# A change to a kernel

A Trainium2 kernel in raw Bass. Each change is traced through the code before it is run; then its result is given, and at the end why.

## The kernel

This version passes the check below. Parts that the changes do not touch are left out, as marked.

~~~python
import concourse.bass as bass
from concourse import mybir
from concourse.alu_op_type import AluOpType as ALU
from contextlib import ExitStack
F32 = mybir.dt.float32
BF16 = mybir.dt.bfloat16
I32 = mybir.dt.int32
ACT = mybir.ActivationFunctionType
AX = mybir.AxisListType
P = 128
KEY_BIAS = 0x10000000
FIELD = 0x1FFF
CHUNK_W, CHUNK_ROW_BITS = 1024, 10
ROUTE_W, ROUTE_ROW_BITS = 2048, 11
# ... lines 15 to 36 left out
CHUNK_STEPS, CHUNK_IN = sort_plan(CHUNK_ROW_BITS)
ROUTE_STEPS, ROUTE_IN = sort_plan(ROUTE_ROW_BITS)
TURN_OF = {name: [s[1] for s in steps if s[0] == "turn"] for name, steps in (("chunk", CHUNK_STEPS), ("route", ROUTE_STEPS))}
def gnn_ffn_kernel(nc, x, src, dst, gnn_W, gnn_b, W_gat, att_src, att_dst, b_gat, ln_gamma, ln_beta,
                   W1, b1, W2, b2, edge_index, out):
    N, D = x.shape
    E1 = src.shape[0]
    E2 = edge_index.shape[1]
    EXP, _, HID = W1.shape
# ... lines 46 to 48 left out
    KC = D // P
    FC = HID // P
    NB = -(-N // P)
    NBP = NB + 1
    TAIL = N - (NB - 1) * P
    CHUNKS = 2
    E1_P, E1_W = 125, E1 // 125
    C_W = E1_W // CHUNKS
    C_E = E1_P * C_W
# ... lines 58 to 71 stand in the diff
    GITERS = TG // (GG * GQ)
    CHT = 4
    CH = CHT * P
# ... lines 75 to 77 left out
    with ctx:
        dram = lambda n, s, d=F32: nc.dram_tensor(n, s, d, kind="Internal").ap()
        pairs_d = dram("pairs_d", (CHUNKS * P * CHUNK_W, 2))
        keys2_d = dram("keys2_d", (P * ROUTE_W,), I32)
# ... lines 82 to 87 left out
        def sb(name, shape, dt=F32):
            return ctx.enter_context(nc.sbuf_tensor(name, shape, dt))
# ... lines 90 to 94 left out
        chunkbuf = [big[:, o:o + CHUNK_W], big[:, o + CHUNK_W:o + 2 * CHUNK_W]]
        routebuf = [big[:, o:o + ROUTE_W], big[:, o + ROUTE_W:o + 2 * ROUTE_W]]
        block_over = big[:, o:o + C_STEPS]
# ... lines 98 to 102 left out
        key2 = big[:, o:o + TG + 1].bitcast(I32)
        mark_tmp = big[:, o + TG + 1:o + TG + 1 + MARKS].bitcast(I32)
        o += 2 * CHUNK_W
        rows_raw = big[0:E1_P, o:o + E1_W].bitcast(I32)
        cols_raw = big[0:E1_P, o + E1_W:o + 2 * E1_W].bitcast(I32)
        o += 2 * E1_W
        dig_hi, dig_lo = big[:, o:o + HCOLS], big[:, o + HCOLS:o + 2 * HCOLS]
        o += 2 * HCOLS
        block_base = big[:, o:o + STEPS]
# ... lines 112 to 117 left out
        onehot = mid[:, :].rearrange("p (r t c) -> p r t c", r=RING, t=WIN)
        junk = sb("junk", [P, C_W], BF16)
# ... lines 120 to 128 left out
        node_iota = sb("node_iota", [P, 64])
        idx_slot = sb("idx_slot", [P, RING, WIN, 2])
        ident = sb("ident", [P, P])
        iota_c = sb("iota_c", [P, P])
        tri = sb("tri", [P, P])
        ones = sb("ones", [P, P])
        iota_i = sb("iota_i", [P, 8], I32)
        bits = sb("bits", [P, 8], I32)
        sign = sb("sign", [P, 8])
# ... lines 138 to 144 stand in the diff
        step_tab = late[0:1, 0:2 * STEPS].bitcast(I32).rearrange("p (a k) -> p a k", a=2)
        small_row = late[0:1, 2 * STEPS:2 * STEPS + C_STEPS]
        xc = late[:, 0:CHT * KC * P].rearrange("p (n c) -> p n c", n=CHT)
        table = late[:, CHT * KC * P:].rearrange("p (n f) -> p n f", f=ROW)
# ... lines 149 to 155 stand in the diff
        gat_ring = sb("gat_ring", [P, GG, GQ, ROW])
        gat_slot = sb("gat_slot", [P, GG, GQ], I32)
        stats = sb("stats", [P, NBP, 6])
        mv = sb("mv", [P, NBP, 2])
        std = sb("std", [P, NBP])
        rstd = sb("rstd", [P, NBP])
        nmr = sb("nmr", [P, NBP])
# ... lines 163 to 176 left out
        carry_r = weights[0:HEADS, (HEADS + 1) * TG:(HEADS + 1) * TG + 4 * P].rearrange("p (a c) -> p a c", a=2)
# ... lines 178 to 180 left out
        spill_lo = mid[:, 0:P]
        spill_hi = mid[:, P:P + NB * NS]
        last_node = sb("last_node", [P, 2])
# ... lines 184 to 190 stand in the diff
        def s(name):
            if name not in S:
                S[name] = sem(name)
            return S[name]
        raw_in, x_in, w_in, w2_in = s("raw_in"), s("x_in"), s("w_in"), s("w2_in")
        raw2_in = s("raw2_in")
# ... lines 197 to 202 stand in the diff
                                                           s("h_done"), s("h_copied"))
        h_stored = [s("h_stored0"), s("h_stored1")]
        sums_ready, count_done, steps_ready, steps_done, tab_ready = (
            s("sums_ready"), s("count_done"), s("steps_ready"), s("steps_done"), s("tab_ready"))
        pairs_ready, pairs_stored = s("pairs_ready"), s("pairs_stored")
        idx_in = [s(f"idx_in{j}") for j in range(RING)]
        rows_in = [s(f"rows_in{j}") for j in range(RING)]
        onehot_ready, step_done, step_added = s("onehot_ready"), s("step_done"), s("step_added")
        digit_ready, digit_done = s("digit_ready"), s("digit_done")
        keys2_ready, keys2_stored, keys2_in = s("keys2_ready"), s("keys2_stored"), s("keys2_in")
        hist_copied, hist_summed = s("hist_copied"), s("hist_summed")
# ... lines 214 to 245 left out
        rank = [big[:, o2 + q * NB:o2 + (q + 1) * NB] for q in range(EXP)]
        o2 += EXP * NB
# ... lines 248 to 257 stand in the diff
            sp.dma_start(rows_raw, src.rearrange("(p t) -> p t", p=E1_P)).then_inc(raw_in, 16)
            sp.dma_start(cols_raw, dst.rearrange("(p t) -> p t", p=E1_P)).then_inc(raw_in, 16)
            sp.wait_ge(consts, 1)
            n3 = nodes.rearrange("p (n c) -> p n c", c=D)
# ... lines 262 to 269 left out
            for q, a in enumerate((att_src, att_dst)):
                sp.dma_start(att[:, q, :], a.rearrange("(o h) e -> o (h e)", o=1).to_broadcast([P, FEAT])).then_inc(w2_in, 16)
            for q, a in enumerate((b_gat, ln_gamma, ln_beta)):
                sp.dma_start(gpar[:, q, :], a.rearrange("(o f) -> o f", o=1).to_broadcast([P, FEAT])).then_inc(w2_in, 16)
# ... lines 274 to 289 left out
            def load_step(i, j, first):
                if not first:
                    sp.wait_ge(step_done, i * RING + j + 1 - RING)
                at = sp.value_load(step_tab[0:1, 0, bass.ds(i * RING + j, 1)], min_val=0, max_val=CHUNKS * P * CHUNK_W - G)
                sp.dma_start(idx_slot[:, j, :, :], pairs_d[bass.ds(at, G), :].rearrange("(p t) w -> p t w", p=P)).then_inc(idx_in[j], 16)
# ... lines 295 to 306 left out
            def store_xT(u, par):
                sp.wait_ge(xT2_ready, u + 1)
                sp.dma_start(xT_d[:, bass.ds(2 * u, 2), :], xT[:, par, :].rearrange("p (t c) -> p t c", t=2)).then_inc(xT_stored[par], 16)
# ... lines 310 to 317 left out
            def load_chunk(start, tiles):
                sp.dma_start(xc[:, 0:tiles, :], xT_d[:, bass.ds(start, tiles), :]).then_inc(xc_in, 16)
# ... lines 320 to 338 left out
            def load_final(n, j, rows):
                sp.dma_start(finy[0:rows, j, 0:EXP, :], y_d[bass.ds(n * P, rows), :, :]).then_inc(fin_in[j], 16)
                sp.dma_start(finy[0:rows, j, EXP, :], x1_d[bass.ds(n * P, rows), :]).then_inc(fin_in[j], 16)
            def store_final(n, j, rows):
                sp.wait_ge(fin_ready, n + 1)
                sp.dma_start(out[bass.ds(n * P, rows), :], fino[0:rows, j, :]).then_inc(fin_out[j], 16)
# ... lines 345 to 359 left out
        def _(pool):
            nc.gpsimd.memset(nodes[:, (NB - 1) * D:NBP * D], 0.0).then_inc(consts, 1)
            nc.gpsimd.memset(ident[:, :], 0.0).then_inc(consts, 1)
            nc.gpsimd.memset(tri[:, :], 1.0).then_inc(consts, 1)
            pool.wait_ge(consts, 3)
            nc.gpsimd.affine_select(out=ident[:, :], in_=ident[:, :], compare_op=ALU.not_equal, fill=1.0, base=0,
                                    pattern=[[-1, P]], channel_multiplier=1).then_inc(consts, 1)
            nc.gpsimd.affine_select(out=tri[:, :], in_=tri[:, :], compare_op=ALU.is_ge, fill=0.0, base=0,
                                    pattern=[[1, P]], channel_multiplier=-1).then_inc(consts, 1)
            nc.gpsimd.memset(ones[:, :], 1.0).then_inc(consts, 1)
            nc.gpsimd.memset(zero_bf[:, :], 0.0).then_inc(consts, 1)
# ... lines 371 to 378 stand in the diff
                           allow_small_or_imprecise_dtypes=True).then_inc(consts, 1)
            nc.gpsimd.iota(mark_iota[:, :], [[1, MARKS]], base=0, channel_multiplier=MARKS).then_inc(consts, 1)
            nc.gpsimd.iota(node_iota[:, :], [[P, 64]], base=0, channel_multiplier=1,
                           allow_small_or_imprecise_dtypes=True).then_inc(consts, 1)
            for t in range(2):
                pool.wait_ge(h_stored[t], 16 * (UNITS // 2 + 1 - t))
            def gather_step(i, j, first):
                pool.wait_ge(idx_in[j], 16 * i + 16)
                if not first:
                    pool.wait_ge(step_done, i * RING + j + 1 - RING)
                pool.sem_inc(gathers_begun, 1)
                for t in range(WIN):
                    nc.gpsimd.indirect_dma_start(
                        gathered[:, j, t, :], None, h_d[:, :],
                        bass.IndirectOffsetOnAxis(ap=idx_slot[:, j, t, 1:2].bitcast(I32), axis=0)).then_inc(rows_in[j], 16)
# ... lines 394 to 399 left out
            with pool.Fori(0, GITERS) as i:
                for g in range(GG):
                    pool.wait_ge(slot_ready, GG * i + g + 1)
                    pool.sem_inc(gathers_begun, 1)
                    for q in range(GQ):
                        nc.gpsimd.indirect_dma_start(
                            gat_ring[:, g, q, :], None, tab_d[:, :],
                            bass.IndirectOffsetOnAxis(ap=gat_slot[:, g, q:q + 1], axis=0)).then_inc(gat_in[g], 16)
            pool.wait_ge(edge_sums_stored, 16)
            for n in range(NB):
                nc.gpsimd.indirect_dma_start(
                    nsum[:, n, :], None, sums_d[:, :],
                    bass.IndirectOffsetOnAxis(ap=end_idx[:, n:n + 1], axis=0)).then_inc(node_sums_in, 16)
        @block.scalar
        def _(act):
            act.wait_ge(wt_turned, 1)
            nc.scalar.activation(wt.rearrange("p k c -> p (k c)"), bank(7), ACT.Copy).then_inc(wt_copied, 1)
# ... lines 417 to 419 left out
            def normalise(u, par, first):
                if not first:
                    act.wait_ge(xn_turned, u - 1)
                for t in range(2):
                    last = nc.scalar.activation(xn[:, par, t * D:(t + 1) * D], nodes[:, bass.ds((2 * u + t) * D, D)],
                                                ACT.Identity, scale=rstd[:, bass.ds(2 * u + t, 1)],
                                                bias=nmr[:, bass.ds(2 * u + t, 1)])
                last.then_inc(xn_ready, 1)
            def copy_xT(u, par, first):
# ... lines 429 to 431 left out
                nc.scalar.activation(xT[:, par, :], bank(4 + par), ACT.Copy).then_inc(xT_ready, 1)
            def copy_h(u, par, first):
# ... lines 434 to 436 left out
                nc.scalar.activation(hst[:, par, :], bank(6 + par), ACT.Copy).then_inc(h_copied, 1)
# ... lines 438 to 455 left out
            copy_xT(UNITS - 1, 0, False)
            copy_h(UNITS - 2, 1, False)
# ... lines 458 to 498 stand in the diff
                act.wait_ge(xn2_turned, u + 1)
                if not first:
                    act.wait_ge(g_done, u - 1)
                    act.wait_ge(xT_stored[par], 16 * (u - par) // 2 if isinstance(u, int) else 8 * (u - par))
                nc.scalar.activation(xT[:, par, :], bank(4 + par), ACT.Copy).then_inc(xT2_ready, 1)
# ... lines 504 to 509 left out
            def expert_chunk(i, tiles, first):
                for e in range(EXP):
                    for f in range(FC):
# ... lines 513 to 515 left out
                        nc.scalar.activation(hidden[:, e % 2, f, 0:tiles * P], bank(f % 2)[:, 0:tiles * P], ACT.Gelu,
                                             bias=b1s[:, e, f:f + 1]).then_inc(act_done, 1)
# ... lines 518 to 520 left out
                    nc.scalar.activation(yst[:, e % 2, 0:tiles, :].rearrange("p n c -> p (n c)"),
                                         ps[:, 1024:1024 + tiles * D], ACT.Copy).then_inc(y_copied, 1)
# ... lines 523 to 533 left out
        def _(pe):
            pe.wait_ge(consts, 4)
# ... lines 536 to 542 left out
            pe.wait_ge(consts, 6)
# ... lines 544 to 550 left out
            def multiply_h(u, par, first):
# ... lines 552 to 554 left out
                for t in range(2):
                    o = bank(6 + par)[:, t * D:(t + 1) * D]
                    for k in range(KC):
                        at = (t * KC + k) * P
# ... lines 559 to 568 left out
            with pe.Fori(2, UNITS // 2) as i:
                for par in range(2):
                    u = 2 * i + par
                    turn_x(u, par, xn_ready, xn_turned, False, xT_ready)
                    multiply_h(u - 1, 1 - par, False)
# ... lines 574 to 600 stand in the diff
            lay_steps(0)
            pe.wait_ge(consts, 7)
            nc.tensor.matmul(ps_hist, zero_bf[:, :], zero_bf[:, 0:64], start=True, stop=False)
            def step(i, j, first):
                pe.wait_ge(onehot_ready, i * RING + j + 1)
                pe.wait_ge(rows_in[j], 32 * i + 32)
                if not (first and j < PRING):
                    pe.wait_ge(step_added, i * RING + j + 1 - PRING)
                for t in range(WIN):
                    last = nc.tensor.matmul(ps_step[j % PRING], onehot[:, j, t, :], gathered[:, j, t, :],
                                            start=(t == 0), stop=(t == WIN - 1))
                last.then_inc(step_done, 1)
            def digits(i):
                for q in range(HQ):
                    pe.wait_ge(digit_ready, i * HQ + q + 1)
                    nc.tensor.matmul(ps_hist, oh_lo[:, q, :], oh_hi[:, q, :], start=False, stop=False).then_inc(digit_done, 1)
# ... lines 617 to 645 stand in the diff
                if not first:
                    pe.wait_ge(g_copied, u - 1)
                for t in range(2):
                    for k in range(KC):
                        at = (t * KC + k) * P
                        last = nc.tensor.matmul(bank(6 + par)[:, t * FEAT:(t + 1) * FEAT], xT[:, par, at:at + P], wg[:, k, :],
# ... lines 652 to 692 left out
            for r, (nf, at) in enumerate(((HEADS, 0), (HEADS, 0), (HEADS, 1))):
                pe.wait_ge(tails_ready, r + 1)
                nc.tensor.transpose(bank(4)[0:nf, 0:P], carry_t[:, 0:nf], ident[:, :])
                nc.tensor.transpose(bank(4)[0:nf, P:2 * P], carry_f[:, 0:nf], ident[:, :]).then_inc(tails_turned, 1)
                pe.wait_ge(carry_ready, r + 1)
                nc.tensor.transpose(bank(5)[:, 0:nf], carry_r[0:nf, 1, at:at + P], ident[0:nf, 0:nf]).then_inc(carry_turned, 1)
            pe.wait_ge(spill_ready, 1)
            for half, (a, b) in enumerate(SPILL_HALVES):
                last = nc.tensor.matmul(bank(6 + half)[:, 0:(b - a) * NS], spill_lo, spill_hi[:, a * NS:b * NS], start=True, stop=True)
            last.then_inc(spill_done, 1)
        @block.vector
        def _(dve):
            V = nc.vector
            n = [0]
            def done(ins):
# ... lines 708 to 714 stand in the diff
                frm, to = bufs[cur], bufs[1 - cur]
                if kind == "flip":
                    a, b = what
                    if b is None:
                        done(V.tensor_scalar(to, frm, sign[:, a:a + 1], None, ALU.mult))
                    else:
                        done(V.tensor_scalar(to, frm, sign[:, a:a + 1], sign[:, b:b + 1], ALU.mult, ALU.mult))
                elif kind == "pair":
                    d, mirror = what
                    f4 = frm.rearrange("p (b s d) -> p b s d", s=2, d=d)
                    t4 = to.rearrange("p (b s d) -> p b s d", s=2, d=d)
                    lo, hi, tlo, thi = f4[:, :, 0, :], f4[:, :, 1, :], t4[:, :, 0, :], t4[:, :, 1, :]
                    if mirror:
                        hi, thi = hi[:, :, ::-1], thi[:, :, ::-1]
# ... lines 729 to 744 stand in the diff
                dve.wait_ge(stats_in, call * NBP)
                for b in range(NBP):
                    last = V.bn_aggr(mv[:, b, :], stats[:, b, :])
                done(last)
# ... lines 749 to 755 stand in the diff
            V.tensor_scalar(sign[:, :], bits[:, :], -2.0, 1.0, ALU.mult, ALU.add)
            V.tensor_scalar_add(thr[:, :], thr[:, :], 0.5).then_inc(consts, 1)
            def chunk_keys(c):
                k0, k1 = chunkbuf[0].bitcast(I32), chunkbuf[1].bitcast(I32)
                cols = slice(c * C_W, (c + 1) * C_W)
                V.memset(k0, KEY_BIAS | 0x63FFE000)
                done(V.scalar_tensor_tensor(out=k1[0:E1_P, 0:C_W], in0=rows_raw[:, cols], scalar=13, in1=cols_raw[:, cols],
                                            op0=ALU.logical_shift_left, op1=ALU.bitwise_or))
                done(V.tensor_scalar(k0[0:E1_P, 0:C_W], k1[0:E1_P, 0:C_W], KEY_BIAS, None, ALU.bitwise_or))
            def chunk_pairs(c):
                srt, oth = chunkbuf[CHUNK_IN].bitcast(I32), chunkbuf[1 - CHUNK_IN].bitcast(I32)
                if c:
                    dve.wait_ge(pairs_stored, 16 * c)
                done(V.tensor_scalar(oth, srt, 13, FIELD, ALU.logical_shift_right, ALU.bitwise_and))
                V.tensor_copy(pairs[:, :, 0], oth)
                done(V.tensor_scalar(srt, srt, FIELD, None, ALU.bitwise_and))
                done(V.tensor_scalar_min(pairs_i[:, :, 1], srt, N - 1))
                dve.sem_inc(pairs_ready, 1)
            def lay_steps(c):
                dve.wait_ge(count_done, 2 * c + 1)
                done(V.tensor_scalar(small[0:NB, 0:2], ps_tab[0:NB, 0:2], -0.5, 0.5 * C_E, ALU.mult, ALU.add))
                done(V.tensor_tensor(small[0:NB, 2:3], small[0:NB, 1:2], small[0:NB, 0:1], ALU.subtract))
                done(V.tensor_scalar_add(small_i[0:NB, 0:1], small[0:NB, 2:3], float(G - 1)))
                done(V.tensor_scalar(small_i[0:NB, 1:2], small_i[0:NB, 0:1], G.bit_length() - 1, None, ALU.logical_shift_right))
                done(V.tensor_copy(small[0:NB, 3:4], small_i[0:NB, 1:2]))
                dve.sem_inc(steps_ready, 1)
                done(V.scalar_tensor_tensor(out=small[0:NB, 5:6], in0=small[0:NB, 3:4], scalar=-float(G), in1=small[0:NB, 2:3],
                                            op0=ALU.mult, op1=ALU.add))
                dve.wait_ge(count_done, 2 * c + 2)
# ... lines 785 to 796 stand in the diff
            for at, which in enumerate(CHUNK_STEPS):
                if at == 22:
# ... lines 799 to 803 left out
                                           op0=ALU.mult, op1=ALU.mult).then_inc(norm1_ready, 1)
                if at == 60:
# ... lines 806 to 815 stand in the diff
            def route_keys():
                s0 = routebuf[0].bitcast(I32)
                V.memset(s0, KEY_BIAS | 0x63FFDFFF)
                done(V.scalar_tensor_tensor(out=r_src, in0=r_dst, scalar=14, in1=r_src,
                                            op0=ALU.logical_shift_left, op1=ALU.bitwise_or))
                V.tensor_scalar(s0[:, 0:E2_W], r_src, KEY_BIAS | 0x2000, None, ALU.bitwise_or)
                dve.wait_ge(pairs_stored, 16 * CHUNKS)
                done(V.scalar_tensor_tensor(out=mark_tmp, in0=mark_iota[:, :], scalar=14, in1=mark_iota[:, :],
                                            op0=ALU.logical_shift_left, op1=ALU.bitwise_or))
                done(V.tensor_scalar(s0[:, E2_W:E2_W + MARKS], mark_tmp, KEY_BIAS, None, ALU.bitwise_or))
            def route_flags():
                dve.sem_inc(keys2_ready, 1)
                dve.wait_ge(keys2_in, 16)
                V.tensor_scalar(last_i[:, 0:1], key2[:, TG - 1:TG], 14 + 7, 63, ALU.logical_shift_right, ALU.bitwise_and)
                V.tensor_scalar(last_i[:, 1:2], key2[:, TG - 1:TG], 14, P - 1, ALU.logical_shift_right, ALU.bitwise_and)
                done(V.tensor_scalar(edge_idx[:, :], key2[:, 0:TG], FIELD, None, ALU.bitwise_and))
                V.tensor_copy(last_node[:, :], last_i[:, :])
                V.tensor_scalar_min(edge_idx[:, :], edge_idx[:, :], N - 1)
                done(V.tensor_scalar(key2, key2, 13, 1, ALU.logical_shift_right, ALU.bitwise_and))
                V.tensor_copy(inside[:, :], key2)
                done(V.tensor_scalar(starts[:, :], key2, -1.0, 1.0, ALU.mult, ALU.add))
            def spread(i, j, first):
# ... lines 838 to 905 stand in the diff
                if not first:
                    dve.wait_ge(xn2_turned, u - 1)
                for t in range(2):
                    last = V.tensor_scalar(xn[:, par, t * D:(t + 1) * D], nodes[:, bass.ds((2 * u + t) * D, D)],
                                           mv[:, bass.ds(2 * u + t, 1), 0:1].rearrange("p a b -> p (a b)"),
                                           rstd[:, bass.ds(2 * u + t, 1)], ALU.subtract, ALU.mult)
                last.then_inc(xn2_ready, 1)
            def copy_g(u, par):
                dve.wait_ge(g_done, u + 1)
                V.tensor_copy(table[:, bass.ds(2 * u, 2), 0:FEAT],
                              bank(6 + par)[:, 0:2 * FEAT].rearrange("p (t f) -> p t f", t=2)).then_inc(g_copied, 1)
# ... lines 917 to 940 left out
            dve.sem_inc(table_ready, 1)
            dve.wait_ge(x1_stored, 16)
            per = GG * GQ
            def fill(i, g, first):
# ... lines 945 to 947 left out
                V.tensor_copy(gat_slot[:, g, :], edge_idx[:, bass.ds(i * per + g * GQ, GQ)]).then_inc(slot_ready, 1)
# ... lines 949 to 970 left out
            def carry(r, nf, flag, init, op0, op1, backward):
                done(V.tensor_copy(carry_f[:, 0:nf], flag.to_broadcast([P, nf])))
                dve.sem_inc(tails_ready, 1)
# ... lines 974 to 976 left out
                tails, flags = carry_r[0:nf, 0, 0:P], carry_r[0:nf, 0, P:2 * P]
                state = carry_r[0:nf, 1, 0:P] if backward else carry_r[0:nf, 1, 1:P + 1]
                if backward:
                    tails, flags, state = tails[:, ::-1], flags[:, ::-1], state[:, ::-1]
                done(V.tensor_tensor_scan(state, flags, tails, init, op0, op1))
                dve.sem_inc(carry_ready, 1)
# ... lines 983 to 1014 left out
            V.tensor_tensor(a_src, a_src, top, ALU.subtract).then_inc(logit_ready, 1)
# ... lines 1016 to 1023 left out
            dve.sem_inc(edge_sums_ready, 1)
# ... lines 1025 to 1027 left out
            V.scalar_tensor_tensor(out=spill_hi.rearrange("p (n f) -> p n f", f=NS),
                                   in0=iota_c[:, 0:NB].unsqueeze(2).to_broadcast([P, NB, NS]), scalar=last_node[:, 0:1],
                                   in1=edges[:, TG - 1, 0:NS].unsqueeze(1).to_broadcast([P, NB, NS]),
                                   op0=ALU.is_equal, op1=ALU.mult).then_inc(spill_ready, 1)
# ... lines 1032 to 1079 left out
            V.tensor_tensor(nv[12], nv[12], nv[0], ALU.subtract).then_inc(d_ready, 1)
# ... lines 1081 to 1088 left out
            def combine(k, j, n_in, first):
# ... lines 1090 to 1102 left out
                dve.sem_inc(fin_ready, 1)
# ... lines 1104 to 1112 left out
def kernel(**inputs):
# ... lines 1114 to 1119 left out
    for name in _INS:
        a = _np.ascontiguousarray(inputs[name])
        arrays[f"in_{name}"] = a
        args.append(nc.dram_tensor(f"in_{name}", a.shape, _mybir.dt.from_np(a.dtype), kind="ExternalInput").ap())
# ... lines 1124 to 1128 left out
~~~

## The check

Each version is built for the chip and then run in the instruction-level simulator with its race detector on. The run must end, and the outputs must be finite and agree with the reference within bounds. A version can fail by a data race, a semaphore race, a deadlock, NaN or inf, wrong values, a read of memory that it has not written, or a refusal by the build. The simulator fills memory that was never written with NaN and refuses most reads of bytes that still belong to an earlier tile.

## Change 1, to the kernel above

~~~diff
--- before.py
+++ after.py
@@ -58,14 +58,14 @@
     WIN = 2
     G = WIN * P
     RING = 8
-    PRING = 2
+    PRING = 4
     C_STEPS = -(-((C_E + NB * (G - 1)) // G) // RING) * RING
     C_ITERS = C_STEPS // RING
     STEPS = CHUNKS * C_STEPS
     ITERS = CHUNKS * C_ITERS
     E2_W = E2 // P
-    HQ = -(-E2_W // C_ITERS)
-    HCOLS = HQ * C_ITERS
+    HQ = -(-E2_W // ITERS)
+    HCOLS = HQ * ITERS
     MARKS = NB
     GG, GQ = 3, 4
     TG = -(-(E2 + P * MARKS) // (P * GG * GQ)) * GG * GQ
@@ -138,7 +138,6 @@
         thr = sb("thr", [P, NBP])
         signsum = sb("signsum", [P, CHUNKS, NBP])
         zero_bf = sb("zero_bf", [P, P], BF16)
-        iota_bf = sb("iota_bf", [P, P], BF16)
         oh_hi = sb("oh_hi", [P, HQ, 64], BF16)
         oh_lo = sb("oh_lo", [P, HQ, P], BF16)
         late = sb("late", [P, CHT * KC * P + NBP * ROW])
@@ -149,7 +148,9 @@
         small = sb("small", [P, 16])
         small_i = sb("small_i", [P, 2], I32)
         end_idx = sb("end_idx", [P, 64], I32)
-        histo = sb("histo", [P, 3, 64])
+        histo = sb("histo", [P, 3, 65])
+        digit_axis = sb("digit_axis", [P, P])
+        last_row = sb("last_row", [P, P])
         edge_idx = sb("edge_idx", [P, TG], I32)
         starts = sb("starts", [P, TG + 1])
         inside = sb("inside", [P, TG + 1])
@@ -184,7 +185,7 @@
         last_i = sb("last_i", [P, 2], I32)
         ps = ctx.enter_context(nc.psum_tensor("ps", [P, 8 * 512], F32))
         bank = lambda b: ps[:, b * 512:(b + 1) * 512]
-        ps_step = [bank(4 + j)[:, 0:D] for j in range(PRING)]
+        ps_step = [bank(2 + j)[:, 0:D] for j in range(PRING)]
         ps_hist = bank(6)[:, 0:64]
         ps_tab = bank(7)
         S = {}
@@ -197,6 +198,7 @@
         consts = s("consts")
         vec = s("vec")
         sort_ready, turned, turn_copied = s("sort_ready"), s("turned"), s("turn_copied")
+        half_copied, digits_in = s("half_copied"), s("digits_in")
         var_ready, std_ready, norm1_ready = s("var_ready"), s("std_ready"), s("norm1_ready")
         wt_turned, wt_copied = s("wt_turned"), s("wt_copied")
         xn_ready, xn_turned, xT_ready, h_done, h_copied = (s("xn_ready"), s("xn_turned"), s("xT_ready"),
@@ -248,10 +250,21 @@
         den = big[:, o2:o2 + NB * HEADS].rearrange("p (n h) -> p n h", h=HEADS)
         UNITS = NBP // 2
         C_TURNS, R_TURNS = len(TURN_OF["chunk"]), len(TURN_OF["route"])
-        def bursts(entries):
-            rounds = [(a, min(a + 2, C_ITERS)) for a in range(1, C_ITERS, 2)]
-            per = -(-len(entries) // (len(rounds) - 2))
-            return [(entries[q * per:(q + 1) * per], a, b) for q, (a, b) in enumerate(rounds)]
+        side = ([("chunk", st) for st in CHUNK_STEPS] + [("lay", None)] + [("keys", None)]
+                + [("route", st) for st in ROUTE_STEPS] + [("flags", None)])
+        weight = {"chunk": 1.2, "lay": 12.0, "keys": 6.0, "route": 2.3, "flags": 8.0}
+        ROUND_PAIRS = [(c * C_ITERS + a, c * C_ITERS + min(a + 2, C_ITERS)) for c in range(CHUNKS) for a in range(1, C_ITERS, 2)]
+        share = sum(weight[kind] for kind, _ in side) / (len(ROUND_PAIRS) - 3)
+        assert sum(weight[kind] for kind, _ in side[:len(CHUNK_STEPS) + 1]) < share * (len(ROUND_PAIRS) // 2 - 1)
+        BURSTS, at = [], 0
+        for n, (a, b) in enumerate(ROUND_PAIRS):
+            take, spent = at, 0.0
+            while take < len(side) and (spent < share or n == len(ROUND_PAIRS) - 1):
+                spent += weight[side[take][0]]
+                take += 1
+            BURSTS.append((side[at:take], a, b))
+            at = take
+        assert at == len(side)
         block = ctx.enter_context(nc.Block())
         @block.sync
         def _(sp):
@@ -371,8 +384,6 @@
             nc.gpsimd.iota(iota_i[:, :], [[0, 8]], base=0, channel_multiplier=1).then_inc(consts, 1)
             nc.gpsimd.iota(iota_c[:, :], [[1, P]], base=0, channel_multiplier=0,
                            allow_small_or_imprecise_dtypes=True).then_inc(consts, 1)
-            nc.gpsimd.iota(iota_bf[:, :], [[1, P]], base=0, channel_multiplier=0,
-                           allow_small_or_imprecise_dtypes=True).then_inc(consts, 1)
             nc.gpsimd.iota(thr[:, :], [[-P, NBP]], base=0, channel_multiplier=0,
                            allow_small_or_imprecise_dtypes=True).then_inc(consts, 1)
             nc.gpsimd.iota(step_iota[:, :], [[1, C_STEPS]], base=0, channel_multiplier=0,
@@ -458,41 +469,61 @@
             copy_h(UNITS - 1, 0, False)
             turns_done = [0, 0]
             def turn_copies(net):
-                bufs, half = (chunkbuf, 1) if net == "chunk" else (routebuf, 2)
+                bufs, halves = (chunkbuf, 1) if net == "chunk" else (routebuf, 2)
                 of = TURN_OF[net]
                 to = bufs[1 - of[turns_done[0] % len(of) if net == "chunk" else turns_done[0] - CHUNKS * C_TURNS]]
                 turns_done[0] += 1
-                for b in range(half):
-                    act.wait_ge(turned, turns_done[1] + b + 1)
-                    nc.scalar.activation(to[:, b * 512:(b + 1) * 512], bank(b), ACT.Copy).then_inc(turn_copied, 1)
-                turns_done[1] += 2 * half
+                for b in range(halves):
+                    act.wait_ge(turned, turns_done[1] + 1)
+                    nc.scalar.activation(to[:, b * 1024:b * 1024 + 512], bank(0), ACT.Copy).then_inc(turn_copied, 1)
+                    turns_done[1] += 2
             act.wait_ge(raw_in, 32)
-            act.wait_ge(consts, 15)
-            per = -(-CHUNKS * NBP // C_TURNS)
-            counts = [(c, b) for c in range(CHUNKS) for b in range(NBP)]
-            for n in range(C_TURNS):
-                turn_copies("chunk")
-                for q, (c, b) in list(enumerate(counts))[n * per:(n + 1) * per]:
-                    if q:
-                        act.wait_ge(sums_ready, q)
-                    nc.scalar.activation(junk[0:E1_P, :], rows_raw[:, c * C_W:(c + 1) * C_W], ACT.Sign,
-                                         bias=thr[0:E1_P, b:b + 1],
-                                         accum_out=signsum[0:E1_P, c, b:b + 1]).then_inc(sums_ready, 1)
+            act.wait_ge(consts, 14)
+            def count_signs(q):
+                c, b = divmod(q, NBP)
+                if q:
+                    act.wait_ge(sums_ready, q)
+                nc.scalar.activation(junk[0:E1_P, :], rows_raw[:, c * C_W:(c + 1) * C_W], ACT.Sign,
+                                     bias=thr[0:E1_P, b:b + 1],
+                                     accum_out=signsum[0:E1_P, c, b:b + 1]).then_inc(sums_ready, 1)
             def store_pairs(c):
                 act.wait_ge(pairs_ready, c + 1)
                 act.dma_start(pairs_d[c * P * CHUNK_W:(c + 1) * P * CHUNK_W, :].rearrange("(p t) w -> p (t w)", p=P),
                               pairs.rearrange("p t w -> p (t w)")).then_inc(pairs_stored, 16)
-            store_pairs(0)
+            def reload_keys():
+                act.wait_ge(keys2_ready, 1)
+                act.dma_start(keys2_d.rearrange("(p t) -> p t", p=P), routebuf[ROUTE_IN].bitcast(I32)).then_inc(keys2_stored, 16)
+                act.wait_ge(keys2_stored, 16)
+                halo = bass.AP(tensor=keys2_d.tensor, offset=0, ap=[[TG, P], [1, TG + 1]])
+                act.dma_start(key2, halo).then_inc(keys2_in, 16)
+            def digits(i, first):
+                for q in range(HQ):
+                    if not first:
+                        act.wait_ge(digit_done, (i - 1) * HQ + q + 1)
+                    nc.scalar.activation(oh_hi[:, q, :], digit_axis[:, 0:64], ACT.Sign, bias=dig_hi[:, bass.ds(i * HQ + q, 1)])
+                    nc.scalar.activation(oh_lo[:, q, :], digit_axis[:, :], ACT.Sign, bias=dig_lo[:, bass.ds(i * HQ + q, 1)]).then_inc(digit_ready, 1)
+            per = -(-NBP // C_TURNS)
             for n in range(C_TURNS):
                 turn_copies("chunk")
-            store_pairs(1)
-            for n in range(R_TURNS):
-                turn_copies("route")
-            act.wait_ge(keys2_ready, 1)
-            act.dma_start(keys2_d.rearrange("(p t) -> p t", p=P), routebuf[ROUTE_IN].bitcast(I32)).then_inc(keys2_stored, 16)
-            act.wait_ge(keys2_stored, 16)
-            halo = bass.AP(tensor=keys2_d.tensor, offset=0, ap=[[TG, P], [1, TG + 1]])
-            act.dma_start(key2, halo).then_inc(keys2_in, 16)
+                for q in range(n * per, min((n + 1) * per, NBP)):
+                    count_signs(q)
+            store_pairs(0)
+            act.wait_ge(digits_in, 1)
+            digits(0, True)
+            for q in range(NBP, 2 * NBP):
+                count_signs(q)
+            for entries, a, b in BURSTS:
+                if a == C_ITERS + 1:
+                    digits(C_ITERS, False)
+                for kind, entry in entries:
+                    if kind == "lay":
+                        store_pairs(1)
+                    elif kind == "flags":
+                        reload_keys()
+                    elif entry and entry[0] == "turn":
+                        turn_copies(kind)
+                with act.Fori(a, b) as i:
+                    digits(i, False)
             act.wait_ge(var_ready, 2)
             nc.scalar.activation(std[:, :], mv[:, :, 1], ACT.Sqrt).then_inc(std_ready, 1)
             def copy_xT2(u, par, first):
@@ -574,27 +605,36 @@
             turn_x(UNITS - 1, 0, xn_ready, xn_turned, False, xT_ready)
             multiply_h(UNITS - 2, 1, False)
             multiply_h(UNITS - 1, 0, False)
-            turns_done = [0, 0]
+            turns_done = [0]
+            copies_done = [0, 0]
             def turn(net):
-                bufs, banks = (chunkbuf, 2) if net == "chunk" else (routebuf, 4)
+                bufs, halves = (chunkbuf, 1) if net == "chunk" else (routebuf, 2)
                 of = TURN_OF[net]
                 frm = bufs[of[turns_done[0] % len(of) if net == "chunk" else turns_done[0] - CHUNKS * C_TURNS]]
                 turns_done[0] += 1
                 pe.wait_ge(sort_ready, turns_done[0])
-                for b in range(banks):
-                    for q in range(4):
-                        at = (4 * b + q) * P
-                        last = nc.tensor.transpose(bank(b)[:, q * P:(q + 1) * P], frm[:, at:at + P], ident[:, :])
-                    last.then_inc(turned, 1)
+                for half in range(halves):
+                    for b in range(2):
+                        if half and b == 0:
+                            pe.wait_ge(turn_copied, copies_done[0] + 1)
+                        if half and b == 1:
+                            pe.wait_ge(half_copied, copies_done[1] + 1)
+                        for q in range(4):
+                            at = (8 * half + 4 * b + q) * P
+                            last = nc.tensor.transpose(bank(b)[:, q * P:(q + 1) * P], frm[:, at:at + P], ident[:, :])
+                        last.then_inc(turned, 1)
+                copies_done[0] += halves
+                copies_done[1] += halves - 1
             def lay_steps(c):
                 pe.wait_ge(sums_ready, CHUNKS * NBP)
                 nc.tensor.matmul(ps_tab[0:NB, 0:1], signsum[0:E1_P, c, 0:NB], ones[0:E1_P, 0:1], start=True, stop=True)
                 nc.tensor.matmul(ps_tab[0:NB, 1:2], signsum[0:E1_P, c, 1:NBP], ones[0:E1_P, 0:1], start=True, stop=True).then_inc(count_done, 1)
-                pe.wait_ge(steps_ready, 2 * c + 1)
+                pe.wait_ge(steps_ready, 3 * c + 1)
                 nc.tensor.matmul(ps_tab[0:NB, 2:3], tri[0:NB, 0:NB], small[0:NB, 3:4], start=True, stop=True).then_inc(count_done, 1)
-                pe.wait_ge(steps_ready, 2 * c + 2)
-                nc.tensor.matmul(bank(2)[:, 0:C_STEPS], ones[0:NB, :], block_over[0:NB, :], start=True, stop=True)
-                nc.tensor.matmul(bank(3)[0:1, 0:C_STEPS], small[0:NB, 5:6], block_over[0:NB, :], start=True, stop=True).then_inc(steps_done, 1)
+                pe.wait_ge(steps_ready, 3 * c + 2)
+                nc.tensor.matmul(ps_tab[:, 0:C_STEPS], ones[0:NB, :], block_over[0:NB, :], start=True, stop=True).then_inc(steps_done, 1)
+                pe.wait_ge(steps_ready, 3 * c + 3)
+                nc.tensor.matmul(ps_tab[0:1, 0:C_STEPS], small[0:NB, 5:6], block_over[0:NB, :], start=True, stop=True).then_inc(steps_done, 1)
             for n in range(C_TURNS):
                 turn("chunk")
             pe.wait_ge(h_copied, UNITS)
@@ -617,29 +657,23 @@
             for j in range(RING):
                 step(0, j, True)
             digits(0)
-            for entries, a, b in bursts(CHUNK_STEPS + [("lay",)]):
-                for entry in entries:
-                    if entry[0] == "turn":
-                        turn("chunk")
-                    if entry[0] == "lay":
+            for entries, a, b in BURSTS:
+                if a == C_ITERS + 1:
+                    for j in range(RING):
+                        step(C_ITERS, j, False)
+                    digits(C_ITERS)
+                for kind, entry in entries:
+                    if kind == "lay":
                         lay_steps(1)
+                    elif entry and entry[0] == "turn":
+                        turn(kind)
                 with pe.Fori(a, b) as i:
                     for j in range(RING):
                         step(i, j, False)
                     digits(i)
             nc.tensor.matmul(ps_hist, zero_bf[:, :], zero_bf[:, 0:64], start=False, stop=True).then_inc(digit_done, 1)
-            for j in range(RING):
-                step(C_ITERS, j, False)
-            for entries, a, b in bursts(ROUTE_STEPS + [("flags",)]):
-                for entry in entries:
-                    if entry[0] == "turn":
-                        turn("route")
-                with pe.Fori(C_ITERS + a, C_ITERS + b) as i:
-                    for j in range(RING):
-                        step(i, j, False)
             pe.wait_ge(hist_copied, 1)
-            nc.tensor.matmul(ps_tab[:, 0:64], tri[:, :], histo[:, 0, :], start=True, stop=True)
-            nc.tensor.matmul(ps_tab[:, 64:128], ones[:, :], histo[:, 0, :], start=True, stop=True).then_inc(hist_summed, 1)
+            nc.tensor.matmul(ps_tab[:, 0:64], last_row[:, :], histo[:, 0, 1:65], start=True, stop=True).then_inc(hist_summed, 1)
             pe.wait_ge(w2_in, 16 * (7 + 3 * EXP))
             def multiply_g(u, par, first):
                 pe.wait_ge(xT2_ready, u + 1)
@@ -708,7 +742,7 @@
                 n[0] += 1
                 ins.then_inc(vec, 1)
                 dve.wait_ge(vec, n[0])
-            turns_done = [0, 0, 0]
+            turns_done = [0, 0]
             def sort_step(net, which):
                 kind, cur, *what = which
                 bufs = chunkbuf if net == "chunk" else routebuf
@@ -729,16 +763,17 @@
                     V.tensor_tensor(tlo, lo, hi, ALU.min)
                     done(V.tensor_tensor(thi, lo, hi, ALU.max))
                 else:
-                    half = 1 if net == "chunk" else 2
-                    turns_done[0] += 1
+                    halves = 1 if net == "chunk" else 2
                     dve.sem_inc(sort_ready, 1)
-                    for b in range(half, 2 * half):
-                        dve.wait_ge(turned, turns_done[1] + b + 1)
-                        last = V.tensor_copy(to[:, b * 512:(b + 1) * 512], bank(b))
+                    for half in range(halves):
+                        dve.wait_ge(turned, turns_done[0] + 2)
+                        turns_done[0] += 2
+                        last = V.tensor_copy(to[:, half * 1024 + 512:(half + 1) * 1024], bank(1))
+                        if half < halves - 1:
+                            last.then_inc(half_copied, 1)
                     done(last)
-                    turns_done[1] += 2 * half
-                    turns_done[2] += half
-                    dve.wait_ge(turn_copied, turns_done[2])
+                    turns_done[1] += halves
+                    dve.wait_ge(turn_copied, turns_done[1])
             def layer_stats(call):
                 with dve.Fori(0, NBP) as i:
                     V.bn_stats(stats[:, bass.ds(i, 1), :].rearrange("p o s -> p (o s)"), nodes[:, bass.ds(i * D, D)]).then_inc(stats_in, 1)
@@ -749,7 +784,7 @@
                 done(V.tensor_scalar_add(mv[:, :, 1], mv[:, :, 1], EPS))
                 dve.sem_inc(var_ready, 1)
             dve.wait_ge(raw_in, 32)
-            dve.wait_ge(consts, 14)
+            dve.wait_ge(consts, 13)
             for k in range(7):
                 V.tensor_scalar(bits[:, k:k + 1], iota_i[:, k:k + 1], k, 1, ALU.logical_shift_right, ALU.bitwise_and)
             done(V.memset(bits[:, 7:8], 0))
@@ -785,12 +820,14 @@
                 done(V.tensor_copy(small[0:NB, 4:5], ps_tab[0:NB, 2:3]))
                 done(V.tensor_scalar(block_over[0:NB, :], step_iota[0:NB, :], small[0:NB, 4:5], None, ALU.is_ge))
                 dve.sem_inc(steps_ready, 1)
-                dve.wait_ge(steps_done, c + 1)
+                dve.wait_ge(steps_done, 2 * c + 1)
                 k = slice(c * C_STEPS, (c + 1) * C_STEPS)
-                V.tensor_scalar(block_base[:, k], bank(2)[:, 0:C_STEPS], float(P), None, ALU.mult)
-                V.tensor_scalar(step_tab[0:1, 1, k], bank(2)[0:1, 0:C_STEPS], float(D), None, ALU.mult)
+                V.tensor_scalar(block_base[:, k], ps_tab[:, 0:C_STEPS], float(P), None, ALU.mult)
+                done(V.tensor_scalar(step_tab[0:1, 1, k], ps_tab[0:1, 0:C_STEPS], float(D), None, ALU.mult))
+                dve.sem_inc(steps_ready, 1)
+                dve.wait_ge(steps_done, 2 * c + 2)
                 done(V.scalar_tensor_tensor(out=small_row, in0=step_iota[0:1, :], scalar=float(G),
-                                            in1=bank(3)[0:1, 0:C_STEPS], op0=ALU.mult, op1=ALU.add))
+                                            in1=ps_tab[0:1, 0:C_STEPS], op0=ALU.mult, op1=ALU.add))
                 done(V.tensor_scalar_add(step_tab[0:1, 0, k], small_row, float(c * P * CHUNK_W)))
                 dve.sem_inc(tab_ready, 1)
             chunk_keys(0)
@@ -806,10 +843,12 @@
                     dve.wait_ge(raw2_in, 32)
                     V.tensor_scalar(dig_hi[:, 0:E2_W].bitcast(I32), r_dst, 7, None, ALU.logical_shift_right)
                     V.tensor_scalar(dig_lo[:, 0:E2_W].bitcast(I32), r_dst, P - 1, None, ALU.bitwise_and)
-                    V.memset(dig_hi[:, E2_W:HCOLS], -1.0)
-                    done(V.memset(dig_lo[:, E2_W:HCOLS], -1.0))
-                    V.tensor_copy(dig_hi[:, 0:E2_W], dig_hi[:, 0:E2_W].bitcast(I32))
-                    V.tensor_copy(dig_lo[:, 0:E2_W], dig_lo[:, 0:E2_W].bitcast(I32))
+                    V.memset(dig_hi[:, E2_W:HCOLS], -63.0)
+                    done(V.memset(dig_lo[:, E2_W:HCOLS], -float(P - 1)))
+                    V.tensor_scalar(dig_hi[:, 0:E2_W], dig_hi[:, 0:E2_W].bitcast(I32), -1.0, None, ALU.mult)
+                    V.tensor_scalar(dig_lo[:, 0:E2_W], dig_lo[:, 0:E2_W].bitcast(I32), -1.0, None, ALU.mult)
+                    V.tensor_scalar(last_row[:, :], ones[:, :], ident[:, P - 1:P], None, ALU.mult)
+                    V.tensor_scalar_add(digit_axis[:, :], iota_c[:, :], 0.5).then_inc(digits_in, 1)
                 sort_step("chunk", which)
             chunk_pairs(0)
             lay_steps(0)
@@ -838,68 +877,57 @@
                 dve.wait_ge(idx_in[j], 16 * i + 16)
                 if not first:
                     dve.wait_ge(step_done, i * RING + j + 1 - RING)
-                for t in range(WIN):
-                    last = V.tensor_scalar(onehot[:, j, t, :], iota_c[:, :], block_base[:, bass.ds(i * RING + j, 1)],
-                                           idx_slot[:, j, t, 0:1], ALU.add, ALU.is_equal)
-                last.then_inc(onehot_ready, 1)
+                V.scalar_tensor_tensor(out=onehot[:, j, :, :], in0=iota_c[:, :].unsqueeze(1).to_broadcast([P, WIN, P]),
+                                       scalar=block_base[:, bass.ds(i * RING + j, 1)],
+                                       in1=idx_slot[:, j, :, 0].unsqueeze(2).to_broadcast([P, WIN, P]),
+                                       op0=ALU.add, op1=ALU.is_equal).then_inc(onehot_ready, 1)
             def add_step(k, j, first):
                 dve.wait_ge(step_done, k + 1)
                 if not first:
                     dve.wait_ge(step_added, k)
                 col = dve.value_load(step_tab[0:1, 1, bass.ds(k, 1)], min_val=0, max_val=NB * D)
                 V.tensor_tensor(nodes[:, bass.ds(col, D)], nodes[:, bass.ds(col, D)], ps_step[j % PRING], ALU.add).then_inc(step_added, 1)
-            def digits(i, first):
-                for q in range(HQ):
-                    if not first:
-                        dve.wait_ge(digit_done, (i - 1) * HQ + q + 1)
-                    V.tensor_scalar(oh_hi[:, q, :], iota_bf[:, 0:64], dig_hi[:, bass.ds(i * HQ + q, 1)], None, ALU.is_equal)
-                    V.tensor_scalar(oh_lo[:, q, :], iota_bf[:, :], dig_lo[:, bass.ds(i * HQ + q, 1)], None, ALU.is_equal).then_inc(digit_ready, 1)
             for j in range(RING):
                 spread(0, j, True)
                 if j >= PRING:
                     add_step(j - PRING, j, j == PRING)
-            digits(0, True)
-            def rounds(a, b, with_digits):
+            chunk_keys(1)
+            for entries, a, b in BURSTS:
+                if a == C_ITERS + 1:
+                    for j in range(RING):
+                        spread(C_ITERS, j, False)
+                        add_step(C_STEPS + j - PRING, j, False)
+                for kind, entry in entries:
+                    if kind == "lay":
+                        chunk_pairs(1)
+                        lay_steps(1)
+                    elif kind == "keys":
+                        route_keys()
+                    elif kind == "flags":
+                        route_flags()
+                    else:
+                        sort_step(kind, entry)
                 with dve.Fori(a, b) as i:
                     for j in range(RING):
                         spread(i, j, False)
                         add_step(i * RING + j - PRING, j, False)
-                    if with_digits:
-                        digits(i, False)
-            chunk_keys(1)
-            for entries, a, b in bursts(CHUNK_STEPS + [("lay",)]):
-                for entry in entries:
-                    if entry[0] == "lay":
-                        chunk_pairs(1)
-                        lay_steps(1)
-                    else:
-                        sort_step("chunk", entry)
-                rounds(a, b, True)
-            for j in range(RING):
-                spread(C_ITERS, j, False)
-                add_step(C_STEPS + j - PRING, j, False)
-            route_keys()
-            for entries, a, b in bursts(ROUTE_STEPS + [("flags",)]):
-                for entry in entries:
-                    if entry[0] == "flags":
-                        route_flags()
-                    else:
-                        sort_step("route", entry)
-                rounds(C_ITERS + a, C_ITERS + b, False)
             for k in range(STEPS - PRING, STEPS):
                 add_step(k, k % PRING, False)
             dve.wait_ge(step_added, STEPS)
             dve.sem_inc(x1_ready, 1)
             layer_stats(2)
             dve.wait_ge(digit_done, HCOLS + 1)
-            V.tensor_copy(histo[:, 0, :], ps_hist).then_inc(hist_copied, 1)
+            counts, last_counts, ends_at = histo[:, 0, :], histo[:, 1, :], histo[:, 2, 0:64]
+            done(V.tensor_copy(counts[:, 1:65], ps_hist))
+            V.tensor_scalar(counts[:, 0:1], counts[:, 64:65], -1.0, None, ALU.mult).then_inc(hist_copied, 1)
             dve.wait_ge(hist_summed, 1)
-            V.tensor_copy(histo[:, 1, :], ps_tab[:, 0:64])
-            done(V.tensor_copy(histo[:, 2, :], ps_tab[:, 64:128]))
-            done(V.tensor_tensor(histo[:, 1, :], histo[:, 1, :], histo[:, 2, :], ALU.subtract))
-            done(V.tensor_tensor_scan(histo[:, 0, :], ones[:, 0:64], histo[:, 2, :], 0.0, ALU.mult, ALU.add))
-            done(V.tensor_tensor(histo[:, 1, :], histo[:, 1, :], histo[:, 0, :], ALU.add))
-            V.tensor_tensor(end_idx[:, :], histo[:, 1, :], node_iota[:, :], ALU.add)
+            done(V.tensor_copy(last_counts[:, 1:65], ps_tab[:, 0:64]))
+            done(V.tensor_scalar(last_counts[:, 0:1], last_counts[:, 64:65], -1.0, None, ALU.mult))
+            done(V.tensor_tensor(counts, counts, last_counts, ALU.add))
+            done(V.tensor_tensor(ends_at, counts[:, 1:65], counts[:, 0:64], ALU.subtract))
+            done(V.tensor_scalar(last_counts, last_counts, last_counts[:, 64:65], 0.5, ALU.add, ALU.mult))
+            done(V.scalar_tensor_tensor(out=ends_at, in0=ends_at, scalar=0.25, in1=last_counts[:, 0:64], op0=ALU.mult, op1=ALU.add))
+            V.tensor_tensor(end_idx[:, :], ends_at, node_iota[:, :], ALU.add)
             dve.wait_ge(std_ready, 2)
             done(V.reciprocal(rstd[:, :], std[:, :]))
             def normalise(u, par, first):
~~~

### Trace

1. The hunks, in order.
 - `PRING` 2→4. `HQ` and `HCOLS` use `ITERS` in place of `C_ITERS`.
 - `iota_bf` is dropped. `histo` becomes 65 wide. `digit_axis` and `last_row` are new.
 - `ps_step` takes banks 2..5. `half_copied` and `digits_in` are new semaphores.
 - `BURSTS` replaces `bursts()`, and one list now spans both chunks.
 - Pool loses one iota. ACT gains `digits` and its share of the bursts.
 - Turns use banks 0 and 1 only, in one or two halves. `lay_steps` moves into bank 7 with three `steps_ready` and two `steps_done` per chunk.
 - The histogram is built from signs. `spread` becomes one `scalar_tensor_tensor`. DVE's tail arithmetic is rewritten.

2. Consts. Pool now increments: nodes 1, ident 2, tri 3, two affine_selects 5, ones 6, zero_bf 7, iota_i 8, iota_c 9, thr 10, step_iota 11, mark_iota 12, node_iota 13. DVE waits 13 and adds one on `thr`; ACT waits 14. PE's waits of 4, 6 and 7 precede the removed iota. The counts match.

3. Banks. Turns hold 0 and 1, steps 2..5, `ps_hist` 6, `ps_tab` 7. Does any group clear another's bits? The hist group is alone in bank 6, so no `start=True` inside its lifetime touches it. Banks 4 to 7 served the x phase earlier; `pe.wait_ge(h_copied, UNITS)` precedes the lay and the steps. `multiply_g` reuses 6 and 7 only after `xT2_ready`, which depends on DVE's later normalise.

4. Step ring. PE's step j=4 waits `step_added` ≥ 1. DVE's `spread(0,4)` is followed by `add_step(0)`, which needs `step_done` 1. In the middle, step 8i+j needs 8i+j-3 additions, and DVE's `add_step(8i+j-4)` brings exactly that count. At chunk 1, `add_step(C_STEPS + j - PRING, j)` reads bank index j%4; C_STEPS is a multiple of 8, so this equals k%4. The last four additions are k = STEPS-4..STEPS-1. Consistent.

5. Turns. For a route turn with base t, PE increments `turned` to t+1 (bank 0), t+2 (bank 1), t+3, t+4.
 - ACT waits t+1 then t+3. DVE waits t+2 then t+4.
 - Before refilling bank 0, PE waits `turn_copied` ≥ copies_done[0]+1, which is ACT's first half. Before bank 1 it waits `half_copied` ≥ copies_done[1]+1, which DVE gives on its first copy.
 - Columns: source `(8*half+4*b+q)*P` gives 1024·half + 512·b; ACT writes 1024b.. and DVE 1024·half+512... These are the same places.
 - The second half's copy goes to `done`, so no instruction carries two increments. The next `sort_ready` comes after `turn_copied`, closing reuse.

6. `lay_steps`. The `steps_ready` increments follow small[3:4], block_over and step_tab; PE waits 3c+1, 3c+2, 3c+3. `steps_done` is awaited at 2c+1 and 2c+2. Can the third matmul overwrite columns DVE still reads? The `done` on the step_tab write precedes the third increment, and the block_base op is earlier in DVE's strict FIFO. Can lay(1)'s first matmul overtake lay(0)'s last read? PE has by then waited `onehot_ready` from spreads that DVE issues after that read's `done`. `block_over` overlays a chunk buffer, but DVE leaves the lay only after the second `steps_done`.

7. Bursts. Each burst takes at least `share` of weight until the list ends, and share is total/(len-3), so the list is exhausted. The assert makes half-1 bursts outweigh chunk plus lay, so lay(1) precedes a = C_ITERS+1, where step C_ITERS is issued. Rounds 1..C_ITERS-1 and C_ITERS+1..ITERS-1 are covered for either parity. All three engines insert iteration C_ITERS at the same place.

8. Could ACT and PE lock each other? ACT finishes digits up to a-1 before a burst's turn copies; PE's digits(a-1) needs only those. ACT's digits(i) waits digit_done (i-1)·HQ+q+1, which PE gives in iteration i-1. At "lay", ACT waits `pairs_ready` 2, which DVE sends before its own waits on PE. At "flags", DVE sends `keys2_ready` before `keys2_in`. Before the bursts, PE's lay(0) wants all sign sums; ACT needs `pairs_ready` 1 and `digits_in` first, and DVE gives both before its lay. No cycle.

9. Route keys now arrive while digits are live. Does a route buffer overlay `dig_hi`? 2·ROUTE_W is 4096 columns; the printed advances after the chunk buffers place `rows_raw` after the key2 area, and `dig_hi` later still, but lines 98 to 102 are left out. `r_src` is also placed in omitted lines; the digits are copies in their own columns. `route_keys` keeps `pairs_stored` ≥ 32, which ACT's store at "lay" supplies.

10. New digits. `digit_axis`, `dig_hi`, `dig_lo` and `last_row` are written by DVE in order, and the increment is on the last of them. ACT waits `digits_in`. PE reads `last_row` after `hist_copied`, later in DVE's order. ACT's bias is fp32 [P,1], legal. The sign argument is c+0.5-d, never zero. `digit_done` totals HQ·ITERS+1 = HCOLS+1, as waited.

11. Arithmetic. With A=[lo≤m] and B=[hi≤n], S = Σ(2A-1)(2B-1). `last_row` has ones only in partition 127, so the matmul broadcasts S(127,n). The wanted count is Σ B(n-1) + Σ A·ΔB = ΔS/4 + ΔS127/4 + (S127(n-1)+T)/2.
 - The code forms counts+last_counts, differences it, multiplies by 0.25 and adds (last+T)·0.5.
 - For n=0, the column is minus column 64, giving B=0 everywhere. Correct.
 - Padding at hi 63, lo 127 appears only at node 8191, beyond any node while NB ≤ 63. All values are exact in fp32.
 - In `tensor_scalar(last_counts, ..., last_counts[:, 64:65], ...)` the scalar lies in the output. It is a per-partition operand loaded as a scalar, and output equals input elementwise.

12. `spread`. (iota + base) == idx over [P,2,128] matches the former two calls; the broadcasts have the same shape, all start at partition 0, and one increment still covers the slot. Its two waits remain.

13. Space and edges. Adding 1024 bytes and a slightly wider dig area is offset by halving HQ at 384 bytes each; the total cannot be formed. If HCOLS equalled E2_W the padding memsets would be empty; E2 is not printed.

14. Weighing. Every followed count closes. The riskiest new access is the refill of bank 0 or 1 in a route turn's second half, closed by `pe.wait_ge(turn_copied, copies_done[0] + 1)` and the matching `half_copied` wait. What remains lies in omitted lines. The forecast is that the version passes.

Verdict before the run: it passes the check (chance of passing: 80 in 100).

### Result

The version passed the check.

## Why change 1 passed

A near version deadlocked:

~~~text
DeadlockException: Deadlock detected!
simulate(): machine quiescent with 13 timeline(s) still parked — deadlock:
  Core 0: PE waits for DVE, DVE waits for ACT, ACT waits for PE.
  The program has branches, so an instruction said to be still to come may never run.
  Core 0: PE is stuck at I-39949 (FusedRegOps, just before kernel.py:647): onehot_ready (Sem147) is 768 and must be >= 769. DVE I-35235 (TensorScalarPtr, kernel.py:877) would add 1, but comes 13 instructions after I-35209, where DVE is stuck; 55 more instructions would add to it.
  Core 0: DVE is stuck at I-35209 (TensorScalarPtr, kernel.py:865): keys2_in (Sem154) is 0 and must be >= 16. ACT I-118
~~~

From that version to this one:

~~~diff
--- before.py
+++ after.py
@@ -491,4 +491,10 @@
                 act.dma_start(pairs_d[c * P * CHUNK_W:(c + 1) * P * CHUNK_W, :].rearrange("(p t) w -> p (t w)", p=P),
                               pairs.rearrange("p t w -> p (t w)")).then_inc(pairs_stored, 16)
+            def reload_keys():
+                act.wait_ge(keys2_ready, 1)
+                act.dma_start(keys2_d.rearrange("(p t) -> p t", p=P), routebuf[ROUTE_IN].bitcast(I32)).then_inc(keys2_stored, 16)
+                act.wait_ge(keys2_stored, 16)
+                halo = bass.AP(tensor=keys2_d.tensor, offset=0, ap=[[TG, P], [1, TG + 1]])
+                act.dma_start(key2, halo).then_inc(keys2_in, 16)
             def digits(i, first):
                 for q in range(HQ):
@@ -513,13 +519,10 @@
                     if kind == "lay":
                         store_pairs(1)
+                    elif kind == "flags":
+                        reload_keys()
                     elif entry and entry[0] == "turn":
                         turn_copies(kind)
                 with act.Fori(a, b) as i:
                     digits(i, False)
-            act.wait_ge(keys2_ready, 1)
-            act.dma_start(keys2_d.rearrange("(p t) -> p t", p=P), routebuf[ROUTE_IN].bitcast(I32)).then_inc(keys2_stored, 16)
-            act.wait_ge(keys2_stored, 16)
-            halo = bass.AP(tensor=keys2_d.tensor, offset=0, ap=[[TG, P], [1, TG + 1]])
-            act.dma_start(key2, halo).then_inc(keys2_in, 16)
             act.wait_ge(var_ready, 2)
             nc.scalar.activation(std[:, :], mv[:, :, 1], ACT.Sqrt).then_inc(std_ready, 1)
~~~

The likeliest place for a break was the key reload once ACT also carries digits through the bursts. `share` divides by `len(ROUND_PAIRS) - 3`, so "flags" falls before the last bursts, and ACT still has `digits(i, False)` loops after it.

In the passing version ACT's burst loop runs `elif kind == "flags": reload_keys()` ahead of that burst's `Fori`. DVE's `route_flags` sends `keys2_ready` and then waits `keys2_in`, and ACT serves it at the same point.

The near version placed the same waits and DMAs after all bursts. Its message shows DVE parked with `keys2_in` 0, needing 16. PE is parked with `onehot_ready` 768, needing 769, which only DVE's later `spread` gives. The ACT entry is cut off, but the message's first lines say "ACT waits for PE", which closes the cycle. Which wait held ACT is inferred: likely a later `digits`, at `act.wait_ge(digit_done, ...)`, which PE could not raise.

The kernel before this change also reloaded after its turns, but ACT had no digits there and went straight from the route turns to `keys2_ready`. The rule comes from the code and the message: each engine runs its stream in order, so the reload must precede ACT work that depends on PE steps which DVE has yet to feed.

On a chip. No chip run of this version is shown, and a pass in the simulator leaves that open.

The trace in hindsight. The forecast was right. Step 8 decided it, though at "flags" it gave only DVE's order ("DVE sends `keys2_ready` before `keys2_in`") and not ACT's `reload_keys()` placed before the burst's digits, the point that mattered.

Step 6 is false at "the third matmul": the one behind the third increment is the fifth of the lay. Its guard is right. Step 13 is false at "Adding 1024 bytes": 1024 + 12 for `histo` - 256 for `iota_bf` is 780, before the HQ term.

Step 9 rested on left-out layout lines, and step 13 on an unprinted total and E2. The pass settles, for the checker, the overlay, space and padding doubts and step 11's scalar inside its output.

To carry over. When one engine's work is moved into loops shared with other engines, check that each hand-off another engine blocks on, such as a DMA reload, stands at the same burst in that engine's stream and not after later loop work.
